# Setup phase: per-weight load semaphores for Wk, Wq and Wv, reordered weight transposes, new PSUM bank for the third ternary weight, and low-part products interleaved with the first layer norm

A Trainium2 kernel in raw Bass, reviewed for correctness before it was run.

## The reference

~~~python
import numpy as np
import jax
import jax.numpy as jnp
def _softmax(x, axis=-1):
    return jax.nn.softmax(x, axis=axis)
def _gelu(x):
    return jax.nn.gelu(x, approximate=True)
def _silu(x):
    return jax.nn.silu(x)
def _sigmoid(x):
    return jax.nn.sigmoid(x)
def _layernorm(x, axis=-1, eps=1e-05):
    m = jnp.mean(x, axis=axis, keepdims=True)
    v = jnp.var(x, axis=axis, keepdims=True)
    return (x - m) / jnp.sqrt(v + eps)
def _scatter_add(tgt, idx, src, axis=0):
    return tgt.at[idx].add(src)
def _segment_sum(src, seg, n):
    return jax.ops.segment_sum(src, seg, n)
kernel_name = 'mk_xattn_ffn_d1_seqx_r8_e0f634'
def setup_inputs(seed: int=0):
    np.random.seed(seed)
    _w = jnp.asarray
    def _rec_inputs():
        import jax
        import jax.numpy as jnp
        _rk = jax.random.key(seed)
        x = -0.0002928 + 1 * jax.random.normal(jax.random.fold_in(_rk, 1), (128, 64, 128), jnp.float32)
        _lenS = 64 - jax.random.randint(jax.random.fold_in(_rk, 7), (128,), 0, max(1, 64 // 4) + 1, jnp.int32)
        _lenS2 = 64 - jax.random.randint(jax.random.fold_in(_rk, 8), (128,), 0, max(1, 64 // 4) + 1, jnp.int32)
        _ctx_1024P = jax.random.normal(jax.random.fold_in(_rk, 11), (128, 16, 128), jnp.float32)
        _ctx_1024c = jax.random.dirichlet(jax.random.fold_in(_rk, 511), 0.3 * jnp.ones((16,), jnp.float32), (128, 64))
        _ctx_1024t = jnp.einsum('bsk,bkd->bsd', _ctx_1024c, _ctx_1024P)
        _ctx_1024t = _ctx_1024t * jax.lax.rsqrt(jnp.mean(jnp.square(_ctx_1024t)) + 1e-12) * 0.953939
        ctx_1024 = -1.39393e-06 + 0.999914 * (_ctx_1024t + 0.3 * jax.random.normal(jax.random.fold_in(_rk, 611), (128, 64, 128), jnp.float32))
        _validS = jnp.arange(64)[None, :] < _lenS[:, None]
        _validS2 = jnp.arange(64)[None, :] < _lenS2[:, None]
        _causal = jnp.tril(jnp.ones((64, 64), dtype=bool))
        mask_BxS2_bf0 = jnp.logical_not(jnp.ones((128, 64), dtype=bool))
        return (x, ctx_1024, mask_BxS2_bf0)
    x, ctx_1024, mask_BxS2_bf0 = _rec_inputs()
    def _L0_xattn_setup():
        import jax, jax.numpy as jnp
        import numpy as np
        DIM = 128
        HEADS = 16
        DIM_HEAD = 64
        INNER = HEADS * DIM_HEAD
        B, N = (2, 256)
        SCALE = DIM_HEAD ** (-0.5)
        key = jax.random.key(seed)
        ks = jax.random.split(key, 9)
        s_in = 1.0 / np.sqrt(DIM)
        s_inner = 1.0 / np.sqrt(INNER)
        return {'q': jax.random.normal(ks[0], (B, N, DIM), jnp.float32), 'k': jax.random.normal(ks[1], (B, N, DIM), jnp.float32), 'v': jax.random.normal(ks[2], (B, N, DIM), jnp.float32), 'Wq': jax.random.normal(ks[3], (DIM, INNER), jnp.float32) * s_in, 'Wk': jax.random.normal(ks[4], (DIM, INNER), jnp.float32) * s_in, 'Wv': jax.random.normal(ks[5], (DIM, INNER), jnp.float32) * s_in, 'Wo': jax.random.normal(ks[6], (INNER, DIM), jnp.float32) * s_inner, 'bo': jax.random.normal(ks[7], (DIM,), jnp.float32) * s_inner, 'mask': jnp.zeros((B, N), dtype=bool)}
    _L0_xattn_all = _L0_xattn_setup()
    _L0_xattn_in = {k: v for k, v in _L0_xattn_all.items() if k in ('Wq', 'Wk', 'Wv', 'Wo', 'bo')}
    del _L0_xattn_all
    def _L0_ffn_setup():
        import jax, jax.numpy as jnp
        import numpy as np
        HIDDEN = 128
        INNER = 512
        def _weight_quant(w):
            scale = 1.0 / jnp.clip(jnp.mean(jnp.abs(w)), 1e-05)
            wq = jnp.clip(jnp.round(w * scale), -1.0, 1.0) / scale
            return w + jax.lax.stop_gradient(wq - w)
        def _act_quant(x):
            scale = 127.0 / jnp.clip(jnp.max(jnp.abs(x), axis=-1, keepdims=True), 1e-05)
            xq = jnp.clip(jnp.round(x * scale), -128.0, 127.0) / scale
            return x + jax.lax.stop_gradient(xq - x)
        def _bitlinear(x, w):
            return jnp.einsum('bsi,oi->bso', _act_quant(x), _weight_quant(w))
        key = jax.random.key(seed)
        k0, k1, k2, k3 = jax.random.split(key, 4)
        x = jax.random.normal(k0, (4, 256, HIDDEN), dtype=jnp.float32)
        w_gate = jax.random.normal(k1, (INNER, HIDDEN), dtype=jnp.float32) / np.sqrt(HIDDEN)
        w_up = jax.random.normal(k2, (INNER, HIDDEN), dtype=jnp.float32) / np.sqrt(HIDDEN)
        w_down = jax.random.normal(k3, (HIDDEN, INNER), dtype=jnp.float32) / np.sqrt(INNER)
        return {'x': x, 'w_gate': w_gate, 'w_up': w_up, 'w_down': w_down}
    _L0_ffn_all = _L0_ffn_setup()
    _L0_ffn_in = {k: v for k, v in _L0_ffn_all.items() if k in ('w_gate', 'w_up', 'w_down')}
    del _L0_ffn_all
    return {'x': x, 'ctx_1024': ctx_1024, 'mask_BxS2_bf0': mask_BxS2_bf0, 'L0_xattn_Wq': _L0_xattn_in['Wq'], 'L0_xattn_Wk': _L0_xattn_in['Wk'], 'L0_xattn_Wv': _L0_xattn_in['Wv'], 'L0_xattn_Wo': _L0_xattn_in['Wo'], 'L0_xattn_bo': _L0_xattn_in['bo'], 'L0_ffn_w_gate': _L0_ffn_in['w_gate'], 'L0_ffn_w_up': _L0_ffn_in['w_up'], 'L0_ffn_w_down': _L0_ffn_in['w_down']}
def reference(x, ctx_1024, mask_BxS2_bf0, L0_xattn_Wq, L0_xattn_Wk, L0_xattn_Wv, L0_xattn_Wo, L0_xattn_bo, L0_ffn_w_gate, L0_ffn_w_up, L0_ffn_w_down):
    import jax
    import jax.numpy as jnp
    def _L0_xattn_ref(q, k, v, Wq, Wk, Wv, Wo, bo, mask):
        import jax, jax.numpy as jnp
        import numpy as np
        DIM = 128
        HEADS = 16
        DIM_HEAD = 64
        INNER = HEADS * DIM_HEAD
        B, N = (2, 256)
        SCALE = DIM_HEAD ** (-0.5)
        b, n, _ = q.shape
        h, d = (HEADS, DIM_HEAD)
        def split_heads(x):
            return x.reshape(b, n, h, d).transpose(0, 2, 1, 3)
        qh = split_heads(q @ Wq)
        kh = split_heads(k @ Wk)
        vh = split_heads(v @ Wv)
        dots = jnp.einsum('bhid,bhjd->bhij', qh, kh) * SCALE
        mask_value = -jnp.finfo(dots.dtype).max
        dots = jnp.where(mask[:, None, None, :], mask_value, dots)
        causal = jnp.triu(jnp.ones((n, n), dtype=bool), k=1)
        dots = jnp.where(causal[None, None, :, :], mask_value, dots)
        attn = jax.nn.softmax(dots, axis=-1)
        out = jnp.einsum('bhij,bhjd->bhid', attn, vh)
        out = out.transpose(0, 2, 1, 3).reshape(b, n, h * d)
        return out @ Wo + bo
    def _L0_ffn_ref(x, w_gate, w_up, w_down):
        import jax, jax.numpy as jnp
        import numpy as np
        HIDDEN = 128
        INNER = 512
        def _weight_quant(w):
            scale = 1.0 / jnp.clip(jnp.mean(jnp.abs(w)), 1e-05)
            wq = jnp.clip(jnp.round(w * scale), -1.0, 1.0) / scale
            return w + jax.lax.stop_gradient(wq - w)
        def _act_quant(x):
            scale = 127.0 / jnp.clip(jnp.max(jnp.abs(x), axis=-1, keepdims=True), 1e-05)
            xq = jnp.clip(jnp.round(x * scale), -128.0, 127.0) / scale
            return x + jax.lax.stop_gradient(xq - x)
        def _bitlinear(x, w):
            return jnp.einsum('bsi,oi->bso', _act_quant(x), _weight_quant(w))
        gate = jax.nn.silu(_bitlinear(x, w_gate))
        up = _bitlinear(x, w_up)
        return _bitlinear(gate * up, w_down)
    x = x + _L0_xattn_ref(_layernorm(x, axis=-1), ctx_1024, ctx_1024, L0_xattn_Wq, L0_xattn_Wk, L0_xattn_Wv, L0_xattn_Wo, L0_xattn_bo, mask_BxS2_bf0)
    x = x + _L0_ffn_ref(_layernorm(x, axis=-1), L0_ffn_w_gate, L0_ffn_w_up, L0_ffn_w_down)
    return x
_drawn_inputs = setup_inputs
def setup_inputs(seed=0):
    import zlib
    import numpy as np
    out = dict(_drawn_inputs(seed))
    spreads = {}
    factors = {}
    for name, (base, spread) in spreads.items():
        noise = np.random.default_rng([zlib.crc32(name.encode()), seed]).standard_normal(out[name].shape)
        drawn = base * np.exp(spread * noise) if base else spread * noise
        out[name] = jnp.asarray(drawn.astype(out[name].dtype))
    for name, factor in factors.items():
        out[name] = (out[name] * factor).astype(out[name].dtype)
    return out
~~~

## The kernel before

This version passed the check below.

~~~python
import math
from contextlib import ExitStack
import numpy as np
import concourse.bass as bass
from concourse import mybir
F32 = mybir.dt.float32
F32R = mybir.dt.float32r
BF16 = mybir.dt.bfloat16
U8 = mybir.dt.uint8
ALU = mybir.AluOpType
ACT = mybir.ActivationFunctionType
AX = mybir.AxisListType.X
P = 128
FLT_MAX = float(np.finfo(np.float32).max)
ROUND = 1.5 * 2.0**23
EPS_LN = 1e-5
EPS_Q = 1e-5
QMAX = 127.0
def build(nc, x, ctx, mask, wq, wk, wv, wo, bo, w_gate, w_up, w_down, ident, causal, chooser, out):
    B, S, D = x.shape
    INNER = wq.shape[1]
    DH = 64
    H = INNER // DH
    HP = H // 2
    F = w_gate.shape[0]
    FB = F // P
    PAIRS = B * S // P
    GP = 4
    GROUPS = PAIRS // GP
    BODY = 2 * GP
    BODIES = PAIRS // BODY
    BANK = 512
    SCALE = DH ** -0.5
    assert D == P and 2 * S == P and H == 16 and PAIRS % BODY == 0 and F == BANK
    tok = lambda a: a.rearrange("b s d -> (b s) d").rearrange("(g q p) d -> g p q d", q=GP, p=P)
    x_g, ctx_g, out_g = tok(x), tok(ctx), tok(out)
    with ExitStack() as es:
        sb = lambda name, shape, dt=F32: es.enter_context(nc.sbuf_tensor(name, shape, dt))
        sem = lambda name: es.enter_context(nc.semaphore(name))
        ps = lambda name, n: es.enter_context(nc.psum_tensor(name, [P, n * BANK], F32))
        ps_s = ps("ps_s", 2)
        ps_kv = ps("ps_kv", 2)
        ps_a = ps("ps_a", 1)
        ps_b = ps("ps_b", 1)
        ps_g = ps("ps_g", 1)
        ps_u = ps("ps_u", 1)
        id_sb = sb("id_sb", [P, P])
        causal_sb = sb("causal_sb", [P, S])
        bo_sb = sb("bo_sb", [P, D])
        m_hi = sb("m_hi", [P, 2, HP, D], F32R)
        m_lo = sb("m_lo", [P, 2, HP, D], F32R)
        n_hi = sb("n_hi", [P, 2, HP, D], F32R)
        n_lo = sb("n_lo", [P, 2, HP, D], F32R)
        wg_t = sb("wg_t", [P, F], BF16)
        wu_t = sb("wu_t", [P, F], BF16)
        wd_t = sb("wd_t", [P, FB, D], BF16)
        ws = sb("ws", [P, 3])
        ws_rec = sb("ws_rec", [P, 3])
        ws_half = sb("ws_half", [P, 1])
        neg_half = sb("neg_half", [P, 1])
        neg_round = sb("neg_round", [P, 1])
        bias_sb = sb("bias_sb", [P, PAIRS, S])
        ctx_in = [sb(f"ctx_in{i}", [P, GP, D]) for i in range(2)]
        x_in = [sb(f"x_in{i}", [P, GP, D]) for i in range(2)]
        x_res = [sb(f"x_res{i}", [P, GP, D]) for i in range(2)]
        xn = [sb(f"xn{i}", [P, GP, D]) for i in range(2)]
        xn_t = [sb(f"xn_t{i}", [P, GP * P]) for i in range(2)]
        ct_hi = [sb(f"ct_hi{i}", [P, GP * P], F32R) for i in range(2)]
        ct_lo = [sb(f"ct_lo{i}", [P, GP * P], F32R) for i in range(2)]
        kp = [sb(f"kp{i}", [P, H, GP * P]) for i in range(2)]
        x1 = [sb(f"x1_{i}", [P, GP, D]) for i in range(2)]
        vp = [sb(f"vp{i}", [P, 2, HP, D]) for i in range(2)]
        prob = [sb(f"prob{i}", [P, H, S]) for i in range(2)]
        prob_t = sb("prob_t", [P, HP, P])
        row_max = [sb(f"row_max{i}", [P, H]) for i in range(2)]
        row_sum = sb("row_sum", [P, H])
        row_rec = [sb(f"row_rec{i}", [P, H]) for i in range(2)]
        st1, mv1, ve1, rs1 = sb("st1", [P, 6]), sb("mv1", [P, 2]), sb("ve1", [P, 1]), sb("rs1", [P, 1])
        st2, mv2, ve2, rs2 = sb("st2", [P, 6]), sb("mv2", [P, 2]), sb("ve2", [P, 1]), sb("rs2", [P, 1])
        xn2 = sb("xn2", [P, D])
        xq = sb("xq", [P, D])
        xq_t = sb("xq_t", [P, P], BF16)
        amax2, clip2, qs2 = sb("amax2", [P, 1]), sb("clip2", [P, 1]), sb("qs2", [P, 1])
        g_half = sb("g_half", [P, 4])
        h_scale = sb("h_scale", [P, 4])
        o_scale = sb("o_scale", [P, 4])
        tanh_sb = sb("tanh_sb", [P, F])
        gated = sb("gated", [P, F])
        hid = sb("hid", [P, F])
        hid_q = sb("hid_q", [P, F])
        hid_t = sb("hid_t", [P, FB, P], BF16)
        amax3, clip3, rec3, qs3 = (sb(n, [P, 1]) for n in ("amax3", "clip3", "rec3", "qs3"))
        scratch = kp[1][:, :, :].rearrange("p a b -> p (a b)")
        cut = lambda i, n=1024: scratch[:, i * 1024:i * 1024 + n]
        w_raw = [cut(0), cut(1), cut(2)]
        w_t = [cut(3 + i).rearrange("p (a d) -> p a d", d=D) for i in range(3)]
        wo_sb = cut(6).rearrange("p (a d) -> p a d", d=D)
        f_raw = vp[1][:, :, :, :].rearrange("p b a e -> p (b a e)")[:, 0:3 * F].rearrange("p (w f) -> p w f", w=3)
        tern = [hid, hid_q, gated]
        ones_sb = xn2
        f_sum = row_sum
        spare = kp[0][0:2, :, :].rearrange("p a b -> p (a b)")
        mask_bf = spare[:, 2048:4096].bitcast(BF16)
        mask_u8 = spare[:, 4096:5120].bitcast(U8)
        choose_f = sb("choose_f", [2, P])
        choose = sb("choose", [2, P], BF16)
        wqkv_in, wo_in, ffn_in, id_in, mask_in, small_in, bo_in = (sem(n) for n in (
            "wqkv_in", "wo_in", "ffn_in", "id_in", "mask_in", "small_in", "bo_in"))
        ctx_loaded = [sem(f"ctx_loaded{i}") for i in range(2)]
        x_loaded = [sem(f"x_loaded{i}") for i in range(2)]
        xres_loaded = [sem(f"xres_loaded{i}") for i in range(2)]
        stored = [sem(f"stored{i}") for i in range(2)]
        const_set, absum_done, mean_ready, mean_done, tern_step = (sem(n) for n in (
            "const_set", "absum_done", "mean_ready", "mean_done", "tern_step"))
        wt_ready, wt_evac, tern_t, tern_evac = (sem(n) for n in (
            "wt_ready", "wt_evac", "tern_t", "tern_evac"))
        m_ready, m_hi_done, m_lo_done, n_ready, n_hi_done, n_lo_done = (sem(n) for n in (
            "m_ready", "m_hi_done", "m_lo_done", "n_ready", "n_hi_done", "n_lo_done"))
        mask_step, maskrow_ready, bias_done = sem("mask_step"), sem("maskrow_ready"), sem("bias_done")
        ctxt_ready, xnt_ready, k_ready, v_ready, scores_ready = (sem(n) for n in (
            "ctxt_ready", "xnt_ready", "k_ready", "v_ready", "scores_ready"))
        pt_ready, attn_ready, xqt_ready, gate_ready, up_ready, ht_ready, down_ready = (sem(n) for n in (
            "pt_ready", "attn_ready", "xqt_ready", "gate_ready", "up_ready", "ht_ready", "down_ready"))
        ctxt_evac, xnt_evac, k_evac, v_evac, pt_evac, xqt_evac, ht_evac, exp_done, tanh_done = (sem(n) for n in (
            "ctxt_evac", "xnt_evac", "k_evac", "v_evac", "pt_evac", "xqt_evac", "ht_evac", "exp_done", "tanh_done"))
        ctlo_ready, biased, max_done, sum_step, ln1_step, xn_ready = (sem(n) for n in (
            "ctlo_ready", "biased", "max_done", "sum_step", "ln1_step", "xn_ready"))
        x1_done, ln2_step, xq_ready, h_step, hq_ready, x2_done = (sem(n) for n in (
            "x1_done", "ln2_step", "xq_ready", "h_step", "hq_ready", "x2_done"))
        shifted, normed, rstd1_done, rstd2_done, xres_ready = (sem(n) for n in (
            "shifted", "normed", "rstd1_done", "rstd2_done", "xres_ready"))
        HEADS_BY_PARITY = [*range(0, H, 2), *range(1, H, 2)]
        LN1_STEPS, LN2_STEPS, H_STEPS = 3, 9, 7
        def live(it, c, back=0):
            return not isinstance(it, int) or 0 <= BODY * it + c - back < PAIRS
        def group_ahead(it, c, n):
            return not isinstance(it, int) or 2 * it + c // GP + n < GROUPS
        def first(it, c):
            return isinstance(it, int) and it == 0 and c == 0
        def v_bank(it, c, u):
            return (2, 0, 0, 2)[u] if group_ahead(it, c, 1) else (2, 0, 1, 3)[u]
        def slots(eng, slot, tail):
            for c in range(BODY):
                slot(0, c)
            with eng.Fori(1, BODIES - 1) as it:
                for c in range(BODY):
                    slot(it, c)
            for c in range(BODY + tail):
                slot(BODIES - 1, c)
        block = es.enter_context(nc.Block())
        @block.sync
        def _(sp):
            sp.dma_start(mask_u8.rearrange("b (p j) -> b p j", j=S),
                         mask.rearrange("(p b) j -> b p j", b=2)).then_inc(mask_in, 16)
            sp.dma_start(causal_sb[:], causal).then_inc(small_in, 16)
            sp.dma_start(choose_f[:], chooser).then_inc(small_in, 16)
            sp.dma_start(id_sb[:], ident).then_inc(id_in, 16)
            for w, dst in zip((wk, wq, wv), (w_raw[1], w_raw[0], w_raw[2])):
                sp.dma_start(dst, w).then_inc(wqkv_in, 16)
            sp.dma_start(x_in[0][:], x_g[0]).then_inc(x_loaded[0], 16)
            sp.dma_start(ctx_in[0][:], ctx_g[0]).then_inc(ctx_loaded[0], 16)
            for w, t in enumerate((w_gate, w_up)):
                sp.dma_start(f_raw[:, w, :].rearrange("p (a d) -> p a d", d=D),
                             t.rearrange("(a p) d -> p a d", p=P)).then_inc(ffn_in, 16)
            sp.dma_start(f_raw[:, 2, :], w_down).then_inc(ffn_in, 16)
            sp.dma_start(wo_sb, wo.rearrange("(a p) e -> p a e", p=P)).then_inc(wo_in, 16)
            sp.dma_start(bo_sb[:], bo.rearrange("(o d) -> o d", o=1).broadcast_to([P, D])).then_inc(bo_in, 16)
            sp.dma_start(x_in[1][:], x_g[1]).then_inc(x_loaded[1], 16)
            sp.dma_start(ctx_in[1][:], ctx_g[1]).then_inc(ctx_loaded[1], 16)
            sp.dma_start(x_res[0][:], x_g[0]).then_inc(xres_loaded[0], 16)
            def group(it, par):
                g = 2 * it + par
                dyn = lambda v, k: v[g + k] if isinstance(it, int) else v[bass.ds(g + k, 1)].rearrange(
                    "o p q d -> (o p) q d")
                if group_ahead(it, par * GP, 2):
                    sp.wait_ge(xn_ready, GP * g + GP)
                    sp.dma_start(x_in[par][:], dyn(x_g, 2)).then_inc(x_loaded[par], 16)
                    sp.wait_ge(ctxt_ready, g + 1)
                    sp.dma_start(ctx_in[par][:], dyn(ctx_g, 2)).then_inc(ctx_loaded[par], 16)
                if group_ahead(it, par * GP, 1):
                    if not isinstance(it, int) or g:
                        sp.wait_ge(x1_done, GP * g)
                    sp.dma_start(x_res[1 - par][:], dyn(x_g, 1)).then_inc(xres_loaded[1 - par], 16)
                if not isinstance(it, int) or g:
                    sp.wait_ge(x2_done, GP * g)
                    sp.dma_start(dyn(out_g, -1), x1[1 - par][:]).then_inc(stored[1 - par], 16)
            for par in range(2):
                group(0, par)
            with sp.Fori(1, BODIES - 1) as it:
                for par in range(2):
                    group(it, par)
            for par in range(2):
                group(BODIES - 1, par)
            sp.wait_ge(x2_done, PAIRS)
            sp.dma_start(out_g[GROUPS - 1], x1[1][:]).then_inc(stored[1], 16)
            for i in range(2):
                sp.wait_ge(stored[i], 16 * BODIES)
        @block.tensor
        def _(pe):
            mm = nc.tensor.matmul
            banks = [ps_s[:, 0:BANK], ps_s[:, BANK:], ps_kv[:, 0:BANK], ps_kv[:, BANK:],
                     ps_a[:, :], ps_b[:, :], ps_g[:, :], ps_u[:, :]]
            pe.wait_ge(mask_step, 2)
            for k in range(8):
                mm(banks[k], choose[:], mask_bf[:, k * BANK:(k + 1) * BANK],
                   start=True, stop=True).then_inc(maskrow_ready, 1)
            pe.wait_ge(id_in, 16)
            pe.wait_ge(wqkv_in, 48)
            for w in range(3):
                for half in range(2):
                    pe.wait_ge(bias_done, 2 * w + half + 1)
                    for k in range(4):
                        a = 4 * half + k
                        t = nc.tensor.transpose(banks[2 * w + half][:, k * P:(k + 1) * P],
                                                w_raw[w][:, a * P:(a + 1) * P], id_sb[:])
                    t.then_inc(wt_ready, 1)
            pe.wait_ge(wt_evac, 4)
            for par in range(2):
                r = slice(DH * par, DH * par + DH)
                for half in range(2):
                    for k in range(4):
                        a = 4 * half + k
                        t = mm(banks[2 * par + half][:, k * P:(k + 1) * P], w_t[1][r, a, :], w_t[0][r, a, :],
                               start=True, stop=True)
                    t.then_inc(m_ready, 1)
            def transpose_ctx(par):
                for k in range(GP):
                    t = nc.tensor.transpose(ps_b[:, k * P:(k + 1) * P], ctx_in[par][:, k, :], id_sb[:])
                t.then_inc(ctxt_ready, 1)
            def transpose_x(par):
                for k in range(GP):
                    t = nc.tensor.transpose(ps_a[:, k * P:(k + 1) * P], xn[par][:, k, :], id_sb[:])
                t.then_inc(xnt_ready, 1)
            def k_unit(h, par, dst):
                hi, lo = m_hi[:, h % 2, h // 2, :], m_lo[:, h % 2, h // 2, :]
                mm(dst, hi, ct_hi[par][:], start=True, stop=False)
                mm(dst, hi, ct_lo[par][:], start=False, stop=False)
                mm(dst, lo, ct_hi[par][:], start=False, stop=True).then_inc(k_ready, 1)
            pe.wait_ge(ctx_loaded[0], 16)
            pe.wait_ge(wt_evac, 6)
            transpose_ctx(0)
            pe.wait_ge(ctlo_ready, 1)
            pe.wait_ge(bias_done, 8)
            for n, h in enumerate(HEADS_BY_PARITY):
                if n % 4 == 0:
                    pe.wait_ge(m_lo_done, n // 4 + 1)
                elif n == 3:
                    pe.wait_ge(m_lo_done, 2)
                if n == 4:
                    pe.wait_ge(xn_ready, GP)
                    transpose_x(0)
                if n == 8:
                    pe.wait_ge(absum_done, 3)
                    pe.wait_ge(const_set, 3)
                    mm(ps_kv[:, 0:3], ones_sb[:], f_sum[:, 0:3], start=True, stop=True).then_inc(mean_ready, 1)
                if n == 12:
                    pe.wait_ge(ctx_loaded[1], 16)
                    transpose_ctx(1)
                    pe.wait_ge(xn_ready, 2 * GP)
                    pe.wait_ge(xnt_evac, 1)
                    transpose_x(1)
                if n >= 4:
                    pe.wait_ge(k_evac, n - 3)
                k_unit(h, 0, banks[(6, 7, 0, 1)[n % 4]])
            def rest_of_setup():
                def transpose_ternary(w, dst):
                    pe.wait_ge(tern_step, 3 * w + 3)
                    for k in range(4):
                        t = nc.tensor.transpose(dst[:, k * P:(k + 1) * P], tern[w][:, k * P:(k + 1) * P], id_sb[:])
                    t.then_inc(tern_t, 1)
                pe.wait_ge(m_lo_done, 4)
                transpose_ternary(0, banks[2])
                transpose_ternary(1, banks[3])
                pe.wait_ge(wo_in, 16)
                pe.wait_ge(k_evac, H)
                for par in range(2):
                    r = slice(DH * par, DH * par + DH)
                    for half in range(2):
                        if par == 1:
                            pe.wait_ge(ctlo_ready, 2)
                            pe.wait_ge(xnt_evac, 2)
                        for k in range(4):
                            a = 4 * half + k
                            t = mm(banks[(6, 4)[par] + half][:, k * P:(k + 1) * P], w_t[2][r, a, :], wo_sb[r, a, :],
                                   start=True, stop=True)
                        t.then_inc(n_ready, 1)
                pe.wait_ge(tern_evac, 1)
                transpose_ternary(2, banks[2])
            def slot(it, c):
                s = BODY * it + c
                g, q, par = 2 * it + c // GP, c % GP, c // GP % 2
                def v_quarter(u):
                    v_dst = banks[v_bank(it, c, u)]
                    if live(it, c):
                        if first(it, c):
                            pe.wait_ge(n_lo_done, u + 1)
                            if u == 0:
                                pe.wait_ge(tern_evac, 3)
                        if u == 0 and live(it, c, 1):
                            pe.wait_ge(v_evac, 8 * s)
                        elif u == 1:
                            pe.wait_ge(biased, s + 1)
                        elif u and group_ahead(it, c, 1):
                            pe.wait_ge(v_evac, 8 * s + (4, 2)[u == 3])
                        h2, half = u // 2, u % 2
                        hi, lo = (w[:, h2, 4 * half:4 * half + 4, :].rearrange("p a e -> p (a e)") for w in (n_hi, n_lo))
                        cols = slice(q * P, q * P + P)
                        mm(v_dst, ct_hi[par][:, cols], hi, start=True, stop=False)
                        mm(v_dst, ct_hi[par][:, cols], lo, start=False, stop=False)
                        mm(v_dst, ct_lo[par][:, cols], hi, start=False, stop=True).then_inc(v_ready, 1)
                def k_quarter(u):
                    k_dst = banks[3] if u in (0, 3) else banks[1]
                    if live(it, c) and group_ahead(it, c, 1):
                        if u != 1:
                            pe.wait_ge(k_evac, 16 + 4 * s + (0, None, 2, 1)[u])
                        k_unit(4 * q + u, 1 - par, k_dst)
                if live(it, c):
                    if q == 0:
                        pe.wait_ge(k_evac, 16 * g + 16)
                        pe.wait_ge(xnt_evac, g + 1)
                    if first(it, c):
                        pe.wait_ge(mean_done, 1)
                    if live(it, c, 1):
                        pe.wait_ge(v_evac, 8 * s - 2)
                        if not isinstance(it, int) or group_ahead(it, c - 1, 1):
                            pe.wait_ge(k_evac, 16 + 4 * s - 1)
                    for half in range(2):
                        for b in range(2):
                            cols = slice(q * P + b * S, q * P + b * S + S)
                            t = mm(ps_s[b * S:(b + 1) * S, half * BANK:(half + 1) * BANK], xn_t[par][:, cols],
                                   kp[par][:, half * 8:half * 8 + 8, cols], start=True, stop=True)
                    t.then_inc(scores_ready, 1)
                if first(it, c):
                    rest_of_setup()
                if live(it, c, 2):
                    if live(it, c, 3):
                        pe.wait_ge(h_step, H_STEPS * (s - 3) + 2)
                    pe.wait_ge(xq_ready, s - 1)
                    nc.tensor.transpose(ps_u[:, 0:P], xq[:], id_sb[:]).then_inc(xqt_ready, 1)
                if live(it, c) and q == 0 and group_ahead(it, c, 1):
                    pe.wait_ge(ctlo_ready, g + 2)
                    pe.wait_ge(xnt_evac, g + 2)
                if live(it, c, 3):
                    pe.wait_ge(hq_ready, s - 2)
                    for k in range(FB):
                        t = nc.tensor.transpose(ps_b[:, k * P:(k + 1) * P], hid_q[:, k * P:(k + 1) * P], id_sb[:])
                    t.then_inc(ht_ready, 1)
                def prob_transposes(half, dst):
                    for k in range(4):
                        a = 4 * half + k
                        t = nc.tensor.transpose(
                            dst[:, k * P:(k + 1) * P],
                            prob[(c - 1) % 2][:, 2 * a:2 * a + 2, :].rearrange("p h j -> p (h j)"), id_sb[:])
                    t.then_inc(pt_ready, 1)
                if live(it, c, 1):
                    pe.wait_ge(normed, s)
                    if live(it, c, 2):
                        pe.wait_ge(x1_done, s - 1)
                    prob_transposes(0, ps_a)
                if live(it, c, 2):
                    pe.wait_ge(xqt_evac, s - 1)
                    mm(ps_g[:, :], xq_t[:], wg_t[:], start=True, stop=True).then_inc(gate_ready, 1)
                    mm(ps_u[:, :], xq_t[:], wu_t[:], start=True, stop=True).then_inc(up_ready, 1)
                v_quarter(0)
                if live(it, c, 1):
                    if live(it, c, 3):
                        pe.wait_ge(ht_evac, s - 2)
                    prob_transposes(1, ps_b)
                k_quarter(0)
                if live(it, c, 3):
                    pe.wait_ge(ht_evac, s - 2)
                    if live(it, c, 1):
                        pe.wait_ge(pt_evac, 2 * s - 1)
                    for k in range(FB):
                        t = mm(ps_a[:, D:2 * D], hid_t[:, k, :], wd_t[:, k, :], start=(k == 0), stop=(k == FB - 1))
                    t.then_inc(down_ready, 1)
                v_quarter(1)
                k_quarter(1)
                if live(it, c, 1):
                    pe.wait_ge(pt_evac, 2 * s)
                    pe.wait_ge(v_evac, 8 * s)
                    if live(it, c, 3):
                        pe.wait_ge(x2_done, s - 2)
                    for a in range(HP):
                        for b in range(2):
                            t = mm(ps_a[b * S:(b + 1) * S, 0:D], prob_t[:, a, b * S:(b + 1) * S],
                                   vp[(c - 1) % 2][:, b, a, :], start=(a == 0), stop=(a == HP - 1))
                    t.then_inc(attn_ready, 1)
                v_quarter(2)
                k_quarter(2)
                k_quarter(3)
                v_quarter(3)
                if live(it, c) and q == GP - 1 and group_ahead(it, c, 2):
                    pe.wait_ge(ctx_loaded[par], 16 * (it + 2))
                    pe.wait_ge(xn_ready, GP * g + 3 * GP)
                    pe.wait_ge(x1_done, s)
                    transpose_ctx(par)
                    transpose_x(par)
            slots(pe, slot, 4 - 1)
        @block.scalar
        def _(act):
            copy = lambda dst, src, **kw: nc.scalar.activation(dst, src, ACT.Copy, **kw)
            banks = [ps_s[:, 0:BANK], ps_s[:, BANK:], ps_kv[:, 0:BANK], ps_kv[:, BANK:],
                     ps_a[:, :], ps_b[:, :], ps_g[:, :], ps_u[:, :]]
            flat = lambda t: t.rearrange("p a d -> p (a d)")
            for w in range(3):
                for half in range(2):
                    act.wait_ge(wt_ready, 2 * w + half + 1)
                    copy(flat(w_t[w][:, 4 * half:4 * half + 4, :]), banks[2 * w + half]).then_inc(wt_evac, 1)
            for k in range(4):
                act.wait_ge(m_ready, k + 1)
                copy(flat(m_hi[:, k // 2, 4 * (k % 2):4 * (k % 2) + 4, :]), banks[k], scale=SCALE).then_inc(m_hi_done, 1)
            def take_ctx(par, g):
                act.wait_ge(ctxt_ready, g + 1)
                copy(ct_hi[par][:], ps_b[:, :]).then_inc(ctxt_evac, 1)
            def take_x(par, g):
                act.wait_ge(xnt_ready, g + 1)
                copy(xn_t[par][:], ps_a[:, :]).then_inc(xnt_evac, 1)
            def take_k(par, h, n, bank):
                act.wait_ge(k_ready, n)
                copy(kp[par][:, h, :], banks[bank]).then_inc(k_evac, 1)
            take_ctx(0, 0)
            for n, h in enumerate(HEADS_BY_PARITY):
                if n == 4:
                    take_x(0, 0)
                if n == 12:
                    take_ctx(1, 1)
                    take_x(1, 1)
                take_k(0, h, n + 1, (6, 7, 0, 1)[n % 4])
            def rest_of_setup():
                def take_ternary(w, dst):
                    act.wait_ge(tern_t, w + 1)
                    copy(dst, banks[(2, 3, 2)[w]]).then_inc(tern_evac, 1)
                take_ternary(0, wg_t[:, :])
                take_ternary(1, wu_t[:, :])
                for k in range(4):
                    act.wait_ge(n_ready, k + 1)
                    copy(flat(n_hi[:, k // 2, 4 * (k % 2):4 * (k % 2) + 4, :]),
                         banks[(6, 7, 4, 5)[k]]).then_inc(n_hi_done, 1)
                take_ternary(2, flat(wd_t[:, :, :]))
            def exponential(s, c):
                act.wait_ge(shifted, s + 1)
                nc.scalar.activation(prob[c % 2][:], prob[c % 2][:], ACT.Exp).then_inc(exp_done, 1)
            def slot(it, c):
                s = BODY * it + c
                g, q, par = 2 * it + c // GP, c % GP, c // GP % 2
                def take_v(u):
                    if live(it, c):
                        h2, half = u // 2, u % 2
                        act.wait_ge(v_ready, 4 * s + u + 1)
                        for b in range(2):
                            copy(flat(vp[c % 2][h2 * S:(h2 + 1) * S, b, 4 * half:4 * half + 4, :]),
                                 banks[v_bank(it, c, u)][b * S:(b + 1) * S, :]).then_inc(v_evac, 1)
                def take_k_quarter(u):
                    if live(it, c) and group_ahead(it, c, 1):
                        take_k(1 - par, 4 * q + u, 16 + 4 * s + u + 1, (3, 1, 1, 3)[u])
                def take_probs(half, src):
                    if live(it, c, 1):
                        act.wait_ge(pt_ready, 2 * s - 1 + half)
                        copy(flat(prob_t[:, 4 * half:4 * half + 4, :]), src[:, :]).then_inc(pt_evac, 1)
                if first(it, c):
                    rest_of_setup()
                if live(it, c, 2):
                    act.wait_ge(xqt_ready, s - 1)
                    nc.scalar.activation(xq_t[:], ps_u[:, 0:P], ACT.Identity, bias=neg_round[:]).then_inc(xqt_evac, 1)
                if live(it, c, 3):
                    act.wait_ge(ht_ready, s - 2)
                    nc.scalar.activation(flat(hid_t[:, :, :]), ps_b[:, :], ACT.Identity,
                                         bias=neg_round[:]).then_inc(ht_evac, 1)
                take_probs(0, ps_a)
                if live(it, c, 2):
                    act.wait_ge(gate_ready, s - 1)
                    act.wait_ge(ln2_step, LN2_STEPS * (s - 1))
                    nc.scalar.activation(tanh_sb[:], ps_g[:, :], ACT.Tanh,
                                         scale=g_half[:, (c - 2) % 4:(c - 2) % 4 + 1]).then_inc(tanh_done, 1)
                if group_ahead(it, c, 1):
                    take_v(0)
                    take_probs(1, ps_b)
                else:
                    take_probs(1, ps_b)
                    take_v(0)
                take_k_quarter(0)
                filling = isinstance(it, int) and it == 0 and c < 2
                if live(it, c) and not filling:
                    exponential(s, c)
                take_v(1)
                take_k_quarter(1)
                if filling:
                    exponential(s, c)
                take_v(2)
                take_k_quarter(2)
                take_k_quarter(3)
                take_v(3)
                if live(it, c) and q == GP - 1 and group_ahead(it, c, 2):
                    take_ctx(par, g + 2)
                    take_x(par, g + 2)
            slots(act, slot, 3)
        @block.vector
        def _(dve):
            v = nc.vector
            v.memset(ones_sb[:], 1.0).then_inc(const_set, 1)
            v.memset(neg_half[:], -0.5).then_inc(const_set, 1)
            v.memset(neg_round[:], -ROUND).then_inc(const_set, 1)
            banks = [ps_s[:, 0:BANK], ps_s[:, BANK:], ps_kv[:, 0:BANK], ps_kv[:, BANK:],
                     ps_a[:, :], ps_b[:, :], ps_g[:, :], ps_u[:, :]]
            flat = lambda t: t.rearrange("p a d -> p (a d)")
            dve.wait_ge(mask_in, 16)
            v.tensor_copy(mask_bf, mask_u8).then_inc(mask_step, 1)
            dve.wait_ge(small_in, 32)
            v.tensor_copy(choose[:], choose_f[:]).then_inc(mask_step, 1)
            for k in range(8):
                dve.wait_ge(maskrow_ready, k + 1)
                n = BANK // S
                v.scalar_tensor_tensor(bias_sb[:, k * n:(k + 1) * n, :],
                                       banks[k].rearrange("p (n j) -> p n j", j=S), -FLT_MAX,
                                       causal_sb[:].rearrange("p (o j) -> p o j", o=1).broadcast_to([P, n, S]),
                                       ALU.mult, ALU.min).then_inc(bias_done, 1)
            def ln1_stats(par, q, t, first):
                if first is not None:
                    dve.wait_ge(x_loaded[par], first)
                v.bn_stats(st1[:], x_in[par][:, q, :]).then_inc(ln1_step, 1)
            def ln1_aggregate(t):
                v.bn_aggr(mv1[:], st1[:]).then_inc(ln1_step, 1)
                dve.wait_ge(ln1_step, LN1_STEPS * t + 2)
                v.tensor_scalar(ve1[:], mv1[:, 1:2], EPS_LN, None, ALU.add).then_inc(ln1_step, 1)
            def ln1_apply(par, q, t):
                dve.wait_ge(rstd1_done, t + 1)
                v.tensor_scalar(xn[par][:, q, :], x_in[par][:, q, :], mv1[:, 0:1], rs1[:],
                                ALU.subtract, ALU.mult).then_inc(xn_ready, 1)
            def split_ctx(par, g):
                dve.wait_ge(ctxt_evac, g + 1)
                v.tensor_tensor(ct_lo[par][:], ps_b[:, :], ct_hi[par][:].bitcast(F32), ALU.subtract).then_inc(ctlo_ready, 1)
            def low_part(dst, src, hi, factor, done):
                v.scalar_tensor_tensor(flat(dst), src, factor, flat(hi).bitcast(F32),
                                       ALU.mult, ALU.subtract).then_inc(done, 1)
            def m_low(k):
                dve.wait_ge(m_hi_done, k + 1)
                half = slice(4 * (k % 2), 4 * (k % 2) + 4)
                low_part(m_lo[:, k // 2, half, :], banks[k], m_hi[:, k // 2, half, :], SCALE, m_lo_done)
            def first_ln1(par):
                for q in range(GP):
                    t = GP * par + q
                    ln1_stats(par, q, t, 16 if q == 0 else None)
                    dve.wait_ge(ln1_step, LN1_STEPS * t + 1)
                    ln1_aggregate(t)
                    ln1_apply(par, q, t)
            first_ln1(0)
            m_low(0)
            m_low(1)
            split_ctx(0, 0)
            m_low(2)
            m_low(3)
            dve.wait_ge(ffn_in, 48)
            for w in range(3):
                v.tensor_reduce(f_sum[:, w:w + 1], f_raw[:, w, :], AX, ALU.add,
                                apply_absolute_value=True).then_inc(absum_done, 1)
            first_ln1(1)
            dve.wait_ge(mean_ready, 1)
            v.tensor_scalar(ws[:], ps_kv[:, 0:3], 1.0 / (F * D), EPS_Q, ALU.mult, ALU.max).then_inc(mean_done, 1)
            dve.wait_ge(mean_done, 1)
            v.reciprocal(ws_rec[:], ws[:]).then_inc(mean_done, 1)
            v.tensor_scalar(ws_half[:], ws[:, 0:1], 0.5, None, ALU.mult).then_inc(mean_done, 1)
            dve.wait_ge(mean_done, 3)
            for w in range(3):
                v.tensor_scalar(tern[w][:], f_raw[:, w, :], ws_rec[:, w:w + 1], ROUND,
                                ALU.mult, ALU.add).then_inc(tern_step, 1)
                dve.wait_ge(tern_step, 3 * w + 1)
                v.tensor_scalar(tern[w][:], tern[w][:], ROUND, 1.0, ALU.subtract, ALU.min).then_inc(tern_step, 1)
                dve.wait_ge(tern_step, 3 * w + 2)
                v.tensor_scalar(tern[w][:], tern[w][:], -1.0, None, ALU.max).then_inc(tern_step, 1)
            split_ctx(1, 1)
            def rest_of_setup():
                for k in range(4):
                    dve.wait_ge(n_hi_done, k + 1)
                    half = slice(4 * (k % 2), 4 * (k % 2) + 4)
                    low_part(n_lo[:, k // 2, half, :], banks[(6, 7, 4, 5)[k]], n_hi[:, k // 2, half, :], 1.0, n_lo_done)
            def slot(it, c):
                s = BODY * it + c
                g, q, par = 2 * it + c // GP, c % GP, c // GP % 2
                if live(it, c) and q == 0 and group_ahead(it, c, 1) and not first(it, c):
                    split_ctx(1 - par, g + 1)
                if live(it, c):
                    dve.wait_ge(scores_ready, s + 1)
                    pair_bias = bias_sb[:, s:s + 1, :] if isinstance(it, int) else bias_sb[:, bass.ds(s, 1), :]
                    v.tensor_tensor(prob[c % 2][:], ps_s[:, :].rearrange("p (h j) -> p h j", j=S),
                                    pair_bias.broadcast_to([P, H, S]), ALU.add).then_inc(biased, 1)
                    dve.wait_ge(biased, s + 1)
                    v.tensor_reduce(row_max[c % 2][:], prob[c % 2][:], AX, ALU.max).then_inc(max_done, 1)
                if first(it, c):
                    rest_of_setup()
                ffn, ahead = live(it, c, 2), live(it, c) and group_ahead(it, c, 2)
                kf, f = (c - 2) % 4, H_STEPS * (s - 2)
                if ahead:
                    ln1_stats(par, q, s + BODY, 16 * (it + 2) if q == 0 else None)
                    dve.wait_ge(ln1_step, LN1_STEPS * (s + BODY) + 1)
                if ffn:
                    dve.wait_ge(tanh_done, s - 1)
                    v.scalar_tensor_tensor(gated[:], tanh_sb[:], 1.0, ps_g[:, :], ALU.add, ALU.mult).then_inc(h_step, 1)
                if ahead:
                    ln1_aggregate(s + BODY)
                if live(it, c, 3):
                    dve.wait_ge(h_step, H_STEPS * (s - 2))
                    dve.wait_ge(down_ready, s - 2)
                    d = (c - 3) % BODY
                    o = x1[d // GP][:, d % GP, :]
                    v.scalar_tensor_tensor(o, ps_a[:, D:2 * D], o_scale[:, d % 4:d % 4 + 1], o,
                                           ALU.mult, ALU.add).then_inc(x2_done, 1)
                if ffn:
                    dve.wait_ge(h_step, f + 1)
                    dve.wait_ge(up_ready, s - 1)
                    v.tensor_tensor(hid[:], gated[:], ps_u[:, :], ALU.mult).then_inc(h_step, 1)
                if ffn:
                    dve.wait_ge(h_step, f + 2)
                    v.tensor_reduce(amax3[:], hid[:], AX, ALU.max, apply_absolute_value=True).then_inc(h_step, 1)
                    dve.wait_ge(h_step, f + 3)
                    v.tensor_scalar(clip3[:], amax3[:], h_scale[:, kf:kf + 1], EPS_Q, ALU.mult, ALU.max).then_inc(h_step, 1)
                    dve.wait_ge(h_step, f + 4)
                    v.reciprocal(rec3[:], clip3[:]).then_inc(h_step, 1)
                    dve.wait_ge(h_step, f + 5)
                    v.tensor_scalar(qs3[:], rec3[:], h_scale[:, kf:kf + 1], QMAX, ALU.mult, ALU.mult).then_inc(h_step, 1)
                if ahead:
                    ln1_apply(par, q, s + BODY)
                if ffn:
                    dve.wait_ge(h_step, f + 6)
                    if live(it, c, 3):
                        dve.wait_ge(ht_ready, s - 2)
                    v.tensor_scalar(hid_q[:], hid[:], qs3[:], ROUND, ALU.mult, ALU.add).then_inc(hq_ready, 1)
                if live(it, c, 1):
                    d = (c - 1) % BODY
                    kn, n = d % 4, LN2_STEPS * (s - 1)
                    x1_d = x1[d // GP][:, kn, :]
                    if kn == 0:
                        if isinstance(it, int):
                            gd = (s - 1) // GP
                            dve.wait_ge(xres_ready, gd + 1)
                            if gd >= 2:
                                dve.wait_ge(stored[gd % 2], 16 * (gd // 2))
                        else:
                            dve.wait_ge(xres_ready, 2 * it + d // GP + 1)
                            dve.wait_ge(stored[d // GP], 16 * it)
                    dve.wait_ge(attn_ready, s)
                    v.tensor_tensor(x1_d, ps_a[:, 0:D], x_res[d // GP][:, kn, :], ALU.add).then_inc(x1_done, 1)
                    dve.wait_ge(x1_done, s)
                    v.bn_stats(st2[:], x1_d).then_inc(ln2_step, 1)
                    dve.wait_ge(ln2_step, n + 1)
                if ffn:
                    v.tensor_scalar(o_scale[:, kf:kf + 1], clip3[:], ws[:, 2:3], 1.0 / QMAX,
                                    ALU.mult, ALU.mult).then_inc(h_step, 1)
                if live(it, c, 1):
                    v.bn_aggr(mv2[:], st2[:]).then_inc(ln2_step, 1)
                    dve.wait_ge(ln2_step, n + 2)
                    v.tensor_scalar(ve2[:], mv2[:, 1:2], EPS_LN, None, ALU.add).then_inc(ln2_step, 1)
                if live(it, c):
                    dve.wait_ge(exp_done, s + 1)
                    v.tensor_reduce(row_sum[:], prob[c % 2][:], AX, ALU.add).then_inc(sum_step, 1)
                    dve.wait_ge(sum_step, 2 * s + 1)
                    v.reciprocal(row_rec[c % 2][:], row_sum[:]).then_inc(sum_step, 1)
                if live(it, c, 1):
                    dve.wait_ge(rstd2_done, s)
                    v.tensor_scalar(xn2[:], x1_d, mv2[:, 0:1], rs2[:], ALU.subtract, ALU.mult).then_inc(ln2_step, 1)
                    dve.wait_ge(ln2_step, n + 4)
                    v.tensor_reduce(amax2[:], xn2[:], AX, ALU.max, apply_absolute_value=True).then_inc(ln2_step, 1)
                    dve.wait_ge(ln2_step, n + 5)
                    v.tensor_scalar(clip2[:], amax2[:], EPS_Q, 1.0 / QMAX, ALU.max, ALU.mult).then_inc(ln2_step, 1)
                    dve.wait_ge(ln2_step, n + 6)
                    v.reciprocal(qs2[:], clip2[:]).then_inc(ln2_step, 1)
                    v.tensor_scalar(g_half[:, kn:kn + 1], clip2[:], ws_half[:], None, ALU.mult).then_inc(ln2_step, 1)
                    dve.wait_ge(ln2_step, n + 7)
                    if ffn:
                        dve.wait_ge(xqt_ready, s - 1)
                    v.tensor_scalar(xq[:], xn2[:], qs2[:], ROUND, ALU.mult, ALU.add).then_inc(xq_ready, 1)
                    dve.wait_ge(ln2_step, n + 8)
                    v.tensor_scalar(h_scale[:, kn:kn + 1], g_half[:, kn:kn + 1], clip2[:], ws[:, 1:2],
                                    ALU.mult, ALU.mult).then_inc(ln2_step, 1)
            slots(dve, slot, 3)
        @block.gpsimd
        def _(pool):
            p = nc.gpsimd
            def rstd(dst, src, done):
                p.tensor_tensor(dst[:], src[:], neg_half[:], ALU.pow).then_inc(done, 1)
            def residual(par, g, loaded):
                pool.wait_ge(xres_loaded[par], loaded)
                p.tensor_tensor(x_res[par][:], x_res[par][:],
                                bo_sb[:].rearrange("p (o d) -> p o d", o=1).broadcast_to([P, GP, D]),
                                ALU.add).then_inc(xres_ready, 1)
            pool.wait_ge(const_set, 3)
            for t in range(2 * GP):
                pool.wait_ge(ln1_step, LN1_STEPS * (t + 1))
                rstd(rs1, ve1, rstd1_done)
            pool.wait_ge(bo_in, 16)
            def slot(it, c):
                s = BODY * it + c
                q, par = c % GP, c // GP % 2
                rows = lambda t: t[:].rearrange("p (h o) -> p h o", o=1).broadcast_to([P, H, S])
                if live(it, c) and q == 0:
                    residual(par, 2 * it + par, 16 * (it + 1))
                if live(it, c):
                    pool.wait_ge(max_done, s + 1)
                    p.tensor_tensor(prob[c % 2][:], prob[c % 2][:], rows(row_max[c % 2]),
                                    ALU.subtract).then_inc(shifted, 1)
                if live(it, c) and group_ahead(it, c, 2):
                    pool.wait_ge(ln1_step, LN1_STEPS * (s + BODY + 1))
                    rstd(rs1, ve1, rstd1_done)
                if live(it, c, 1):
                    pool.wait_ge(ln2_step, LN2_STEPS * (s - 1) + 3)
                    rstd(rs2, ve2, rstd2_done)
                if live(it, c):
                    pool.wait_ge(sum_step, 2 * s + 2)
                    p.tensor_tensor(prob[c % 2][:], prob[c % 2][:], rows(row_rec[c % 2]),
                                    ALU.mult).then_inc(normed, 1)
            slots(pool, slot, 3)
_INS = ["x", "ctx_1024", "mask_BxS2_bf0", "L0_xattn_Wq", "L0_xattn_Wk", "L0_xattn_Wv", "L0_xattn_Wo",
        "L0_xattn_bo", "L0_ffn_w_gate", "L0_ffn_w_up", "L0_ffn_w_down"]
def kernel(**inputs):
    import concourse.bacc as bacc
    from concourse.bass_utils import run_bass_kernel_spmd
    nc = bacc.Bacc("TRN2", target_bir_lowering=False, num_devices=1)
    arrays, args = {}, []
    for name in _INS:
        a = np.ascontiguousarray(inputs[name])
        arrays[f"in_{name}"] = a
    S = inputs["x"].shape[1]
    i, j = np.arange(P)[:, None] % S, np.arange(S)[None, :]
    arrays["c_ident"] = np.eye(P, dtype=np.float32)
    arrays["c_causal"] = np.where(j > i, -FLT_MAX, 0.0).astype(np.float32)
    arrays["c_chooser"] = (np.arange(P)[None, :] // S == np.arange(2)[:, None]).astype(np.float32)
    for name, a in arrays.items():
        args.append(nc.dram_tensor(name, a.shape, mybir.dt.from_np(a.dtype), kind="ExternalInput").ap())
    out = nc.dram_tensor("out", inputs["x"].shape, F32, kind="ExternalOutput").ap()
    build(nc, *args, out)
    r = run_bass_kernel_spmd(nc, [arrays], core_ids=[0])
    return r.results[0]["out"]
~~~

## The change

The change shortens the setup before the main loop. Each of Wk, Wq and Wv gets its own load semaphore, so the tensor engine can transpose Wk and Wq and form the per-head Wk·Wqᵀ products before Wv has arrived. The third ternary weight moves to bank 3, so the first value product in bank 2 need not wait for its evacuation. The vector engine fills the wait for the reciprocal standard deviation with the first two low-part subtractions.

~~~diff
--- before.py
+++ after.py
@@ -103,10 +103,11 @@
         mask_bf = spare[:, 2048:4096].bitcast(BF16)
         mask_u8 = spare[:, 4096:5120].bitcast(U8)
         choose_f = sb("choose_f", [2, P])
         choose = sb("choose", [2, P], BF16)
-        wqkv_in, wo_in, ffn_in, id_in, mask_in, small_in, bo_in = (sem(n) for n in (
-            "wqkv_in", "wo_in", "ffn_in", "id_in", "mask_in", "small_in", "bo_in"))
+        wqkv_in = [sem(f"w{n}_in") for n in "kqv"]
+        wo_in, ffn_in, id_in, mask_in, small_in, bo_in = (sem(n) for n in (
+            "wo_in", "ffn_in", "id_in", "mask_in", "small_in", "bo_in"))
         ctx_loaded = [sem(f"ctx_loaded{i}") for i in range(2)]
         x_loaded = [sem(f"x_loaded{i}") for i in range(2)]
         xres_loaded = [sem(f"xres_loaded{i}") for i in range(2)]
         stored = [sem(f"stored{i}") for i in range(2)]
@@ -154,10 +155,10 @@
                          mask.rearrange("(p b) j -> b p j", b=2)).then_inc(mask_in, 16)
             sp.dma_start(causal_sb[:], causal).then_inc(small_in, 16)
             sp.dma_start(choose_f[:], chooser).then_inc(small_in, 16)
             sp.dma_start(id_sb[:], ident).then_inc(id_in, 16)
-            for w, dst in zip((wk, wq, wv), (w_raw[1], w_raw[0], w_raw[2])):
-                sp.dma_start(dst, w).then_inc(wqkv_in, 16)
+            for w, src in enumerate((wk, wq, wv)):
+                sp.dma_start(w_raw[w], src).then_inc(wqkv_in[w], 16)
             sp.dma_start(x_in[0][:], x_g[0]).then_inc(x_loaded[0], 16)
             sp.dma_start(ctx_in[0][:], ctx_g[0]).then_inc(ctx_loaded[0], 16)
             for w, t in enumerate((w_gate, w_up)):
                 sp.dma_start(f_raw[:, w, :].rearrange("p (a d) -> p a d", d=D),
@@ -203,27 +204,30 @@
             pe.wait_ge(mask_step, 2)
             for k in range(8):
                 mm(banks[k], choose[:], mask_bf[:, k * BANK:(k + 1) * BANK],
                    start=True, stop=True).then_inc(maskrow_ready, 1)
-            pe.wait_ge(id_in, 16)
-            pe.wait_ge(wqkv_in, 48)
-            for w in range(3):
+            def transpose_weights(w):
+                pe.wait_ge(wqkv_in[w], 16)
                 for half in range(2):
                     pe.wait_ge(bias_done, 2 * w + half + 1)
                     for k in range(4):
                         a = 4 * half + k
                         t = nc.tensor.transpose(banks[2 * w + half][:, k * P:(k + 1) * P],
                                                 w_raw[w][:, a * P:(a + 1) * P], id_sb[:])
                     t.then_inc(wt_ready, 1)
+            pe.wait_ge(id_in, 16)
+            transpose_weights(0)
+            transpose_weights(1)
             pe.wait_ge(wt_evac, 4)
             for par in range(2):
                 r = slice(DH * par, DH * par + DH)
                 for half in range(2):
                     for k in range(4):
                         a = 4 * half + k
-                        t = mm(banks[2 * par + half][:, k * P:(k + 1) * P], w_t[1][r, a, :], w_t[0][r, a, :],
+                        t = mm(banks[2 * par + half][:, k * P:(k + 1) * P], w_t[0][r, a, :], w_t[1][r, a, :],
                                start=True, stop=True)
                     t.then_inc(m_ready, 1)
+            transpose_weights(2)
             def transpose_ctx(par):
                 for k in range(GP):
                     t = nc.tensor.transpose(ps_b[:, k * P:(k + 1) * P], ctx_in[par][:, k, :], id_sb[:])
                 t.then_inc(ctxt_ready, 1)
@@ -268,10 +272,10 @@
                     for k in range(4):
                         t = nc.tensor.transpose(dst[:, k * P:(k + 1) * P], tern[w][:, k * P:(k + 1) * P], id_sb[:])
                     t.then_inc(tern_t, 1)
                 pe.wait_ge(m_lo_done, 4)
-                transpose_ternary(0, banks[2])
-                transpose_ternary(1, banks[3])
+                for w in range(2):
+                    transpose_ternary(w, banks[2 + w])
                 pe.wait_ge(wo_in, 16)
                 pe.wait_ge(k_evac, H)
                 for par in range(2):
                     r = slice(DH * par, DH * par + DH)
@@ -283,20 +287,18 @@
                             a = 4 * half + k
                             t = mm(banks[(6, 4)[par] + half][:, k * P:(k + 1) * P], w_t[2][r, a, :], wo_sb[r, a, :],
                                    start=True, stop=True)
                         t.then_inc(n_ready, 1)
-                pe.wait_ge(tern_evac, 1)
-                transpose_ternary(2, banks[2])
+                pe.wait_ge(tern_evac, 2)
+                transpose_ternary(2, banks[3])
             def slot(it, c):
                 s = BODY * it + c
                 g, q, par = 2 * it + c // GP, c % GP, c // GP % 2
                 def v_quarter(u):
                     v_dst = banks[v_bank(it, c, u)]
                     if live(it, c):
                         if first(it, c):
                             pe.wait_ge(n_lo_done, u + 1)
-                            if u == 0:
-                                pe.wait_ge(tern_evac, 3)
                         if u == 0 and live(it, c, 1):
                             pe.wait_ge(v_evac, 8 * s)
                         elif u == 1:
                             pe.wait_ge(biased, s + 1)
@@ -310,8 +312,10 @@
                         mm(v_dst, ct_lo[par][:, cols], hi, start=False, stop=True).then_inc(v_ready, 1)
                 def k_quarter(u):
                     k_dst = banks[3] if u in (0, 3) else banks[1]
                     if live(it, c) and group_ahead(it, c, 1):
+                        if first(it, c) and u == 0:
+                            pe.wait_ge(tern_evac, 3)
                         if u != 1:
                             pe.wait_ge(k_evac, 16 + 4 * s + (0, None, 2, 1)[u])
                         k_unit(4 * q + u, 1 - par, k_dst)
                 if live(it, c):
@@ -429,9 +433,9 @@
                 take_k(0, h, n + 1, (6, 7, 0, 1)[n % 4])
             def rest_of_setup():
                 def take_ternary(w, dst):
                     act.wait_ge(tern_t, w + 1)
-                    copy(dst, banks[(2, 3, 2)[w]]).then_inc(tern_evac, 1)
+                    copy(dst, banks[(2, 3, 3)[w]]).then_inc(tern_evac, 1)
                 take_ternary(0, wg_t[:, :])
                 take_ternary(1, wu_t[:, :])
                 for k in range(4):
                     act.wait_ge(n_ready, k + 1)
@@ -536,26 +540,27 @@
             def m_low(k):
                 dve.wait_ge(m_hi_done, k + 1)
                 half = slice(4 * (k % 2), 4 * (k % 2) + 4)
                 low_part(m_lo[:, k // 2, half, :], banks[k], m_hi[:, k // 2, half, :], SCALE, m_lo_done)
-            def first_ln1(par):
-                for q in range(GP):
-                    t = GP * par + q
-                    ln1_stats(par, q, t, 16 if q == 0 else None)
-                    dve.wait_ge(ln1_step, LN1_STEPS * t + 1)
-                    ln1_aggregate(t)
-                    ln1_apply(par, q, t)
-            first_ln1(0)
-            m_low(0)
-            m_low(1)
+            def first_ln1(par, q, meanwhile=None):
+                t = GP * par + q
+                ln1_stats(par, q, t, 16 if q == 0 else None)
+                dve.wait_ge(ln1_step, LN1_STEPS * t + 1)
+                ln1_aggregate(t)
+                if meanwhile is not None:
+                    m_low(meanwhile)
+                ln1_apply(par, q, t)
+            for q in range(GP):
+                first_ln1(0, q, (None, None, 0, 1)[q])
             split_ctx(0, 0)
             m_low(2)
             m_low(3)
             dve.wait_ge(ffn_in, 48)
             for w in range(3):
                 v.tensor_reduce(f_sum[:, w:w + 1], f_raw[:, w, :], AX, ALU.add,
                                 apply_absolute_value=True).then_inc(absum_done, 1)
-            first_ln1(1)
+            for q in range(GP):
+                first_ln1(1, q)
             dve.wait_ge(mean_ready, 1)
             v.tensor_scalar(ws[:], ps_kv[:, 0:3], 1.0 / (F * D), EPS_Q, ALU.mult, ALU.max).then_inc(mean_done, 1)
             dve.wait_ge(mean_done, 1)
             v.reciprocal(ws_rec[:], ws[:]).then_inc(mean_done, 1)
~~~

## The check

The check is the build for the chip, then a run in the instruction-level simulator with its race detector on. The run must end, and the outputs must be finite and agree with the reference within bounds. The ways it can end:

A. it passes
B. a data race: two accesses to the same memory (SBUF, PSUM or DRAM) that nothing orders, a PSUM bank conflict among them
C. a semaphore race: a wait that different increments can meet, or an increment or clear that is not ordered with a wait and can change what the wait sees
D. deadlock or hang: instructions wait on each other for ever, whether the build finds the cycle, the simulator stops, or the run times out
E. NaN or inf turns up in an output or on the way
F. wrong values: finite, but they differ from the reference by more than the check allows
G. a read of memory that was never written or still holds another tile's data, or an access out of bounds
H. the build refuses the kernel: no space, an operand or instruction that the hardware rules do not allow, or a check of the builder such as low-precision accumulation
I. the chip stops the program with an error

## The review, before the run

**Weight renaming.** The old load put Wq in `w_raw[0]` and Wk in `w_raw[1]`, and the product used `w_t[1]` as the stationary operand. The new loop `for w, src in enumerate((wk, wq, wv))` puts Wk in slot 0 and Wq in slot 1. The product becomes `w_t[0][r, a, :], w_t[1][r, a, :]`. Both compute Wk_h·Wq_hᵀ, so M is not transposed. Wv stays in slot 2 and N still reads `w_t[2]`.

**Load semaphores.** Each of the three has one DMA of 16 and one wait of 16. No other reader of `wqkv_in` remains. The kernel holds about 73 semaphores, and the names `wk_in`, `wq_in` and `wv_in` are new.

**Setup order across PE and ACT.**
- PE transposes weights 0 and 1 into banks 0–3 and waits `wt_evac` 4. It forms M in banks 0–3, then transposes weight 2 into banks 4 and 5.
- ACT still takes all six `wt_ready` steps before the first `m_hi`, so it waits for step 5 while M is computed.
- M needs only `wt_evac` 4, which ACT has already given. Weight 2 needs its load and `bias_done` 5 and 6, which DVE gives in its opening loop. There is no cycle.
- The next writes to banks 4 and 5 are `transpose_x(0)` and `transpose_ctx(0)`. Both follow `pe.wait_ge(wt_evac, 6)`.

**DVE interleave.**
- `m_low(0)` and `m_low(1)` now sit between `ln1_aggregate` and `ln1_apply` for q = 2 and 3. They wait on `m_hi_done` 1 and 2.
- That chain runs through PE and ACT without `xn_ready` or `ctlo_ready`, so DVE cannot block itself.
- The argument 0 is handled, since the test is `meanwhile is not None`.
- `mv1` was completed under `ln1_step` 3t+2, and `rs1` is guarded by `rstd1_done`. Pool cannot overwrite `rs1` before the next `ve1`, which DVE issues after the apply. `m_low` touches none of these.
- `m_lo_done` still counts 1 to 4 in order. The k units write bank 0 at n = 2 after `m_lo_done` 1, and bank 1 at n = 3 after `m_lo_done` 2.

**Banks 2 and 3 at the first slot.** This place deserves the least trust, because a wait was removed.
- Ternary 0 goes to bank 2 and ternary 1 to bank 3. PE then waits `tern_evac` 2 and writes ternary 2 to bank 3. ACT reads `banks[(2, 3, 3)[w]]`, which agrees.
- In slot 0, `v_bank` gives bank 2 for u = 0, because `group_ahead(0, 0, 1)` holds with 16 groups. Bank 2 was last read at `tern_evac` 1, which PE has passed. `n_lo_done` 1 covers the operands.
- The first write to bank 3 is `k_quarter(0)`, now guarded by `pe.wait_ge(tern_evac, 3)`. No other PE instruction writes bank 3 between.
- ACT reaches `take_ternary(2)` after `n_hi` and before `take_v(0)`. PE's earlier `v_quarter(0)` waits on DVE's `n_lo`, which waits only on `n_hi_done`. No cycle appears.
- `wd_t` is first read in slot 3, after that wait in PE order. `wg_t` and `wu_t` are read in slot 2, after `tern_evac` 2.

**Mean product in bank 2.** At n = 8 it follows `m_lo_done` 3, so `m_low(2)` has left the bank. Ternary 0 waits `tern_step` 3, which follows DVE's read of the mean.

**Aliased storage.** `w_raw`, `w_t` and `wo_sb` lie in `kp[1]`. Its heads are written by ACT only after `k_ready` from slot 0 on, later in PE order than every weight read. Heads 0–3 (`w_raw[0]`, `w_raw[1]`) go first and heads 4–5 (`w_raw[2]`) in slot 1. `mask_bf` in `kp[0]` and `f_raw` in `vp[1]` keep their old ordering.

**Steady loop.** The new wait is under `first(it, c)`, false inside `Fori`, so trip counts and dynamic waits are unchanged.

**Shapes, dtypes, numerics.** No operand shape, partition start or dtype changed, and the arithmetic is the same.

Chances: A 94%, B 2%, C 0.5%, D 1.5%, E 0.3%, F 1%, G 0.3%, H 0.3%, I 0.1%.
Forecast: A

## The result

The version passed the check.

## Which parts matter

Each of these was run through the same check:

- the change without its part at lines 287 to 298 (from `pe.wait_ge(tern_evac, 1)`) of the kernel before: gave wrong values ("output 0 (128, 64, 128): relative error 1.985e-01 (under 2e-2 is asked for); farthest at (0, 6, 115): 0.3120632767677307 for -1.2419898509979248")

## Why

**Bank of the third ternary weight.** Three pieces of code must agree. PE writes with `transpose_ternary(2, banks[3])`, ACT reads `banks[(2, 3, 3)[w]]`, and each bank's next writer waits for the right evacuation.

Bank 3 held ternary 1 before. ACT releases it at its second `tern_evac`, and PE waits `pe.wait_ge(tern_evac, 2)` before writing there again. The next writer of bank 3 is `k_quarter(0)` in the first slot. It now waits `pe.wait_ge(tern_evac, 3)` under `first(it, c) and u == 0`.

Of the three ternary weights, bank 2 now holds only ternary 0. The wait for 2 already implies that it was read, so `v_quarter(0)`, which writes bank 2 by `v_bank`, can drop its own wait for 3.

The run with one part left out bears on this place. Without the PE hunk, PE still transposes ternary 2 into bank 2 while ACT reads bank 3, which still holds ternary 1. `tern_t` reaches 3 as before, and the old `v_quarter` wait and the new `k_quarter` wait still order every access. ACT therefore fills `wd_t` with the ternary up weight, by the code. The check reported only wrong values, relative error 1.985e-01. No deadlock and no race were reported.

**Waits that do not close a cycle.** In PE's order, the transpose of ternary 2 comes first, then `v_quarter(0)`, then `k_quarter(0)`. In ACT's order, ternaries 0 and 1 come first, then the four `n_hi` copies, then ternary 2, and only then `take_v(0)`. From PE, ACT's third `tern_evac` needs only work that precedes both quarters. `v_quarter(0)` needs `n_lo_done`, for which DVE needs `n_hi_done` and the first scores, both given earlier.

**Weight order.** Slot 0 now holds Wk and slot 1 Wq. The product was swapped with them, to `w_t[0][r, a, :], w_t[1][r, a, :]`, so the stationary operand is still Wk. Swapping only the loads or only the operands would transpose each per-head matrix and give finite wrong scores (not run).

**Weight 2 after M.** ACT takes all six `wt_ready` steps before the first `m_hi`. PE needs only `wt_evac` 4 to form M, then transposes weight 2 into banks 4 and 5, which M does not use. `pe.wait_ge(wt_evac, 6)` still stands before the transposes of ctx and x reuse those banks. Asking for `wt_evac` 6 before M would stop both engines, because the fifth step would then lie behind that wait (not run).

**DVE interleave.** `m_low(0)` and `m_low(1)` wait on `m_hi_done`, which depends on no `xn_ready` and no `ctlo_ready`. The `bias_done` steps it needs come earlier in DVE's stream. `m_low` touches `m_lo`, `m_hi` and banks 0 and 1, not `mv1`, `ve1` or `rs1`. `ln1_apply` keeps its wait on `rstd1_done`. The `m_lo_done` order stays 0 to 3, so the guards of the K units keep their meaning.

**Not settled.** The left-out part holds the bank move, the new wait value and the removed wait together. No run separates them. The swap, the split semaphores and the interleave were not left out in any run, so their necessity rests on reading the code. No timing is shown, so any gain is open. ACT still waits for Wv before `m_hi`.

## On a chip

The pass does not show a run on a chip. The Trainium skill's page "PSUM — Partial Sum Buffer" says that two engines on one bank and quadrant at once raise an error; the code puts a semaphore between the users of each bank it reassigns, so no collision is expected, but no chip run shows this.

## The review in hindsight

The forecast was right. The deciding step was the section on banks 2 and 3, which it named as the place that deserves the least trust. It checked the writer against the reader ("ACT reads `banks[(2, 3, 3)[w]]`, which agrees"), then bank 2's last reader against the removed wait, then the first later writer of bank 3 against the new one. The run with a part left out breaks exactly that writer and reader agreement. The weight renaming was closed the same way, by following both the loads and the product operands. One word in its cycle argument is too strong: DVE's `n_lo` does not wait "only on `n_hi_done`", since in DVE's stream it also follows the wait for the first scores. PE gives those before `v_quarter(0)`, so the conclusion stands.

## What to carry to other kernels

When a staged value moves to another PSUM bank, check four lines together: the producer's bank, the consumer's bank, the wait for the bank's former contents, and the wait of the next writer of both the old and the new bank. If only producer and consumer disagree, every access can still be ordered; the run here with the producer left on the old bank gave finite wrong values. Before dropping a wait, check that an earlier wait on the same engine covers the bank's last read, and look for anything else that relied on the dropped wait. Here the wait now in `k_quarter(0)` still covers the later read of `wd_t`.
